# A change to a kernel

A Trainium2 kernel in raw Bass. Each change is traced through the code before it is run; then its result is given, and at the end why.

## The inputs

From the reference program:

~~~python
kernel_name = 'mk_prb_d1_jaxref_r8_938b06'
~~~

The reference program's inputs, by name, type and shape:

~~~text
L0_attn_x: float32 [16, 256, 128]
L0_attn_ln1_w: float32 [128]
L0_attn_ln1_b: float32 [128]
L0_attn_Wqk: float32 [32, 128]
L0_attn_bqk: float32 [32]
L0_attn_Wv: float32 [256, 128]
L0_attn_bv: float32 [256]
L0_attn_Wg: float32 [256, 128]
L0_attn_bg: float32 [256]
L0_attn_Wo: float32 [128, 256]
L0_attn_bo: float32 [128]
L0_attn_ln2_w: float32 [128]
L0_attn_ln2_b: float32 [128]
L0_attn_gamma: float32 [4, 32]
L0_attn_beta: float32 [4, 32]
L0_attn_pos_emb: float32 [65]
L0_ffn_W_r: float32 [128, 128]
L0_ffn_W_k: float32 [128, 128]
L0_ffn_W_v: float32 [128, 128]
L0_ffn_mu_r: float32 [128]
L0_ffn_mu_k: float32 [128]
~~~

## The kernel

This version passes the check below.

~~~python
from contextlib import ExitStack
import concourse.bass as bass
from concourse import mybir
ALU = mybir.AluOpType
ACT = mybir.ActivationFunctionType
F32 = mybir.dt.float32
F32R = mybir.dt.float32r
BF16 = mybir.dt.bfloat16
P = 128
SEQ = 256
D = 128
QK = 32
E = 256
EC = E // P
GROUP = 64
UNIT = 512
NB = UNIT // SEQ
NT = UNIT // P
MAX_REL = 32
EPS = 1e-5
W_QK, W_V, W_G, W_O, W_R, W_K, W_F = 0, 64, 320, 576, 832, 960, 1088
W_ALL = 1216
V_LN1W, V_LN1B, V_MUR, V_MUK, V_BG, V_BQK, V_HEADS = 0, 1, 2, 3, 4, 6, 7
V_ALL = 11
C_ID, C_ROPE, C_HEADEYE, C_MASK, C_SEL, C_SPLIT = 0, 128, 384, 416, 544, 672
C_ALL = 675
def block_kernel(nc, x, weights, vectors, bv, bo, ln2_w, ln2_b, pos_emb, consts, out):
    tokens = x.shape[0] * x.shape[1]
    units = tokens // UNIT
    assert x.shape[1] == SEQ and tokens % UNIT == 0 and units % 2 == 0 and units >= 4
    x_units = x.rearrange("(u b) (t p) d -> u p (b t) d", b=NB, p=P)
    out_units = out.rearrange("(u b) (t p) d -> u p (b t) d", b=NB, p=P)
    scratch = nc.dram_tensor("bias_rows", (GROUP, P), F32, kind="Internal").ap()
    with ExitStack() as ctx:
        def sb(name, shape, dt=F32):
            return ctx.enter_context(nc.sbuf_tensor(name, shape, dt))
        def sem(name):
            return ctx.enter_context(nc.semaphore(name))
        w = sb("w", [P, W_ALL])
        vec = sb("vec", [P, V_ALL])
        cst = sb("cst", [P, C_ALL])
        brow = sb("brow", [P, E + D])
        bhi = sb("bhi", [P, E + D], BF16)
        bmid = sb("bmid", [P, E + D], BF16)
        brest = sb("brest", [P, E + D])
        brest2 = sb("brest2", [P, E + D])
        bsum = sb("bsum", [P, E + D])
        bsum2 = sb("bsum2", [P, E + D])
        bv3 = sb("bv3", [P, 2, E], BF16)
        bo3 = sb("bo3", [P, NT, D], BF16)
        ones = sb("ones", [P, P], BF16)
        ln2w = sb("ln2w", [P, D])
        ln2b = sb("ln2b", [P, D])
        pos = sb("pos", [2 * MAX_REL + 1, 1])
        posb = sb("posb", [2 * MAX_REL + 1, GROUP])
        biasrow = sb("biasrow", [GROUP, P])
        bias = sb("bias", [P, P])
        heads = sb("heads", [P, 4 * QK])
        mhalf = sb("mhalf", [P, 2, NT])
        table = sb("table", [P, 1])
        wf = sb("wf", [P, D])
        wn = sb("wn", [P, W_O])
        whi = sb("whi", [P, W_O], F32R)
        wlo = sb("wlo", [P, W_O], F32R)
        ln1b_wide = sb("ln1b_wide", [P, P])
        pbias = sb("pbias", [P, EC + 1])
        X = [sb(f"X{p}", [P, NT, D]) for p in range(2)]
        st = sb("st", [P, NT, 6])
        mv = sb("mv", [P, NT, 2])
        var = sb("var", [P, 2, NT])
        rstd = sb("rstd", [P, 2, NT])
        shift1 = sb("shift1", [P, NT])
        xn = sb("xn", [P, NT, D])
        xa = sb("xa", [P, NT, D])
        xnT = sb("xnT", [P, NB, SEQ + 1])
        xhi = sb("xhi", [P, UNIT], F32R)
        xlo = sb("xlo", [P, UNIT], F32R)
        step = sb("step", [P, NB, SEQ])
        xr = sb("xr", [P, NB, SEQ])
        xk = sb("xk", [P, NB, SEQ])
        kr = sb("kr", [P, UNIT])
        kact = sb("kact", [P, UNIT])
        rt = sb("rt", [P, UNIT])
        ffn = sb("ffn", [P, UNIT])
        xb = sb("xb", [P, NT, D])
        rest = sb("rest", [P, UNIT])
        s = sb("s", [2 * QK, UNIT])
        Z = sb("Z", [P, NB, SEQ])
        hd = sb("hd", [P, UNIT])
        k = sb("k", [QK, UNIT])
        lk = sb("lk", [P, NT, QK])
        v = sb("v", [P, NT, E])
        g = [sb(f"g{p}", [P, EC, UNIT]) for p in range(2)]
        a1 = sb("a1", [P, NT, P])
        a2 = sb("a2", [P, NT, P])
        kv = sb("kv", [2 * QK, NB, E])
        gated = sb("gated", [P, EC, UNIT])
        st2 = sb("st2", [P, NT, 6])
        mv2 = sb("mv2", [P, NT, 2])
        var3 = sb("var3", [P, NT])
        rstd3 = sb("rstd3", [P, NT])
        o1 = sb("o1", [P, NT, D])
        Y = sb("Y", [P, NT, D])
        ps = ctx.enter_context(nc.psum_tensor("ps", [P, 8, 512], F32))
        ident = cst[:, C_ID:C_ID + P]
        rope = cst[:, C_ROPE:C_ROPE + SEQ]
        p_lk = p_kv = p_qk = ps[:, 0, :]
        p_heads = p_k = ps[:, 1, :]
        p_r = p_o = ps[:, 2, :]
        p_att = p_v = ps[:, 3:5, :]
        p_scores = p_ffn = ps[:, 5, :]
        p_xn, p_xa = ps[:, 6, :], ps[:, 7, :]
        p_posrow = ps[0:GROUP, 3, 0:P]
        p_g = ps[:, 6:8, :]
        w_loaded, vec_loaded, cst_loaded = sem("w_loaded"), sem("vec_loaded"), sem("cst_loaded")
        brow_loaded, ln2_loaded, pos_loaded = sem("brow_loaded"), sem("ln2_loaded"), sem("pos_loaded")
        biasrow_stored, bias_loaded = sem("biasrow_stored"), sem("bias_loaded")
        x_loaded = [sem(f"x_loaded{p}") for p in range(2)]
        y_stored = sem("y_stored")
        setup_dve, setup_pe, setup_pool = sem("setup_dve"), sem("setup_pe"), sem("setup_pool")
        split_step, posrow_ready, heads_built = sem("split_step"), sem("posrow_ready"), sem("heads_built")
        w_split, pbias_done, pbias_ready = sem("w_split"), sem("pbias_done"), sem("pbias_ready")
        stats_ready, aggr_ready, var_ready = sem("stats_ready"), sem("aggr_ready"), sem("var_ready")
        rstd_ready, shift1_ready = sem("rstd_ready"), sem("shift1_ready")
        xa_ready, xn_ready, xT_done = sem("xa_ready"), sem("xn_ready"), sem("xT_done")
        xaT_done = sem("xaT_done")
        xhi_ready, xlo_ready, xnT_ready = sem("xhi_ready"), sem("xlo_ready"), sem("xnT_ready")
        step_ready, mix_ready = sem("step_ready"), sem("mix_ready")
        qk_done, s_ready, Z_ready = sem("qk_done"), sem("s_ready"), sem("Z_ready")
        heads_done, lk_done = sem("heads_done"), sem("lk_done")
        heads_ready, lk_ready = sem("heads_ready"), sem("lk_ready")
        g_done, g_ready, v_done, v_ready = sem("g_done"), sem("g_ready"), sem("v_done"), sem("v_ready")
        scores_done, a1_ready, a2_ready = sem("scores_done"), sem("a1_ready"), sem("a2_ready")
        k_done, kr_ready, kact_ready = sem("k_done"), sem("kr_ready"), sem("kact_ready")
        r_done, rt_ready = sem("r_done"), sem("rt_ready")
        ffnv_done, ffn_ready, xb_ready, rest_ready = (
            sem("ffnv_done"), sem("ffn_ready"), sem("xb_ready"), sem("rest_ready"))
        kv_done, kv_ready = sem("kv_done"), sem("kv_ready")
        att_done, gated_ready, o_done = sem("att_done"), sem("gated_ready"), sem("o_done")
        stats3_ready, aggr3_ready, var3_ready, rstd3_ready, o1_ready, y_ready = (
            sem("stats3_ready"), sem("aggr3_ready"), sem("var3_ready"), sem("rstd3_ready"),
            sem("o1_ready"), sem("y_ready"))
        block = ctx.enter_context(nc.Block())
        def later(u):
            return not isinstance(u, int) or u > 0
        def pipeline(eng, first, slot, last=None):
            first()
            slot(0, 0, True)
            with eng.Fori(0, units // 2 - 1) as j:
                slot(j, 1, True)
                slot(j + 1, 0, True)
            slot(units // 2 - 1, 1, False)
            if last:
                last()
        def following(i, p):
            return (i, 1) if p == 0 else (i + 1, 0)
        @block.sync
        def _(sp):
            sp.dma_start(X[0][:], x_units[0]).then_inc(x_loaded[0], 16)
            sp.dma_start(w[:], weights).then_inc(w_loaded, 16)
            sp.dma_start(X[1][:], x_units[1]).then_inc(x_loaded[1], 16)
            sp.wait_ge(posrow_ready, 1)
            sp.dma_start(scratch, biasrow[:]).then_inc(biasrow_stored, 16)
            sp.wait_ge(biasrow_stored, 16)
            skewed = bass.AP(scratch.tensor, GROUP - 1, [[P - 1, GROUP], [1, GROUP]])
            sp.wait_ge(posrow_ready, 2)
            for h in range(P // GROUP):
                at = slice(h * GROUP, (h + 1) * GROUP)
                sp.dma_start(bias[at, at], skewed).then_inc(bias_loaded, 16)
            def slot(i, p, load):
                u = i * 2 + p
                if load:
                    sp.wait_ge(xa_ready, u + 1)
                    sp.wait_ge(xn_ready, u + 1)
                    sp.wait_ge(xb_ready, u + 1)
                    sp.dma_start(X[p][:], x_units[u + 2]).then_inc(x_loaded[p], 16)
                sp.wait_ge(y_ready, NT * (u + 1))
                sp.dma_start(out_units[u], Y[:]).then_inc(y_stored, 16)
            slot(0, 0, True)
            with sp.Fori(0, units // 2 - 2) as j:
                slot(j, 1, True)
                slot(j + 1, 0, True)
            slot(units // 2 - 2, 1, True)
            slot(units // 2 - 1, 0, False)
            slot(units // 2 - 1, 1, False)
            sp.wait_ge(y_stored, 16 * units)
        @block.gpsimd
        def _(pool):
            pool.memset(mhalf[:], -0.5).then_inc(setup_pool, 1)
            pool.memset(ones[:], 1.0).then_inc(setup_pool, 1)
            for b in range(NB):
                pool.memset(xnT[:, b, 0:1], 0.0).then_inc(setup_pool, 1)
            pool.wait_ge(setup_pool, 2 + NB)
            def rstds(n):
                pool.wait_ge(var_ready, 2 * (n + 1))
                if later(n):
                    pool.wait_ge(xa_ready, n)
                    pool.wait_ge(xn_ready, n)
                pool.tensor_tensor(rstd[:], var[:], mhalf[:], ALU.pow).then_inc(rstd_ready, 1)
            def first():
                rstds(0)
                pool.wait_ge(cst_loaded, 16)
                pool.wait_ge(vec_loaded, 16)
                for h in range(4):
                    pool.tensor_scalar(heads[:, h * QK:(h + 1) * QK], cst[:, C_HEADEYE:C_HEADEYE + QK],
                                       vec[:, V_HEADS + h:V_HEADS + h + 1], None, ALU.mult
                                       ).then_inc(heads_built, 1)
                for b in range(NB):
                    pool.tensor_copy(Z[:, b, :], rope).then_inc(heads_built, 1)
                pool.wait_ge(heads_built, 4 + NB)
            def slot(i, p, more):
                u = i * 2 + p
                pool.wait_ge(xnT_ready, u + 1)
                if later(u):
                    pool.wait_ge(mix_ready, 2 * u)
                pool.tensor_tensor(step[:], xnT[:, :, 1:SEQ + 1], xnT[:, :, 0:SEQ],
                                   ALU.subtract).then_inc(step_ready, 1)
                pool.wait_ge(s_ready, u + 1)
                if later(u):
                    pool.wait_ge(heads_done, u)
                pool.tensor_tensor(Z[0:2 * QK, :, :], s[:].rearrange("p (b n) -> p b n", b=NB),
                                   rope[0:2 * QK, :].unsqueeze(1).to_broadcast([2 * QK, NB, SEQ]),
                                   ALU.mult).then_inc(Z_ready, 1)
                if more:
                    rstds(u + 1)
                pool.wait_ge(ln2_loaded, 32)
                pool.wait_ge(x_loaded[p], 16 * (i + 1))
                if later(u):
                    pool.wait_ge(rest_ready, u)
                pool.tensor_tensor(xb[:], X[p][:], ln2b[:].unsqueeze(1).to_broadcast([P, NT, D]),
                                   ALU.add).then_inc(xb_ready, 1)
                if later(u):
                    rstd3s(u - 1)
                pool.wait_ge(kr_ready, u + 1)
                if later(u):
                    pool.wait_ge(ffnv_done, u)
                pool.tensor_tensor(kact[:], kr[:], kr[:], ALU.mult).then_inc(kact_ready, 1)
                pool.wait_ge(ffn_ready, u + 1)
                pool.wait_ge(xb_ready, u + 1)
                if later(u):
                    pool.wait_ge(y_ready, NT * u)
                pool.tensor_tensor(rest[:], ffn[:], xb[:].rearrange("p t d -> p (t d)"),
                                   ALU.add).then_inc(rest_ready, 1)
            def rstd3s(n):
                pool.wait_ge(var3_ready, n + 1)
                if later(n):
                    pool.wait_ge(y_ready, NT * n)
                pool.tensor_tensor(rstd3[:], var3[:], mhalf[:, 0, :], ALU.pow).then_inc(rstd3_ready, 1)
            def last():
                rstd3s(units - 1)
            pipeline(pool, first, slot, last)
        @block.vector
        def _(dve):
            def put(ins, n):
                ins.then_inc(split_step, 1)
                dve.wait_ge(split_step, n)
            def split_weights():
                dve.wait_ge(w_loaded, 16)
                dve.tensor_scalar(wn[:], w[:, 0:W_O], vec[:, V_LN1W:V_LN1W + 1], None, ALU.mult
                                  ).then_inc(w_split, 1)
                dve.wait_ge(w_split, 1)
                dve.tensor_copy(whi[:], wn[:]).then_inc(w_split, 1)
                dve.wait_ge(w_split, 2)
                dve.tensor_tensor(wlo[:], wn[:], whi[:].bitcast(F32), ALU.subtract
                                  ).then_inc(w_split, 1)
            def column_biases():
                dve.wait_ge(pbias_done, 2)
                dve.tensor_tensor(pbias[:], vec[:, V_BG:V_BG + EC + 1], p_scores[:, E:E + EC + 1],
                                  ALU.add).then_inc(pbias_ready, 1)
            def row_biases():
                dve.wait_ge(brow_loaded, 32)
                put(dve.tensor_tensor(brow[:, 0:E], brow[:, 0:E], p_v[:, 1, 0:E], ALU.add), 1)
                put(dve.tensor_copy(bhi[:], brow[:]), 2)
                put(dve.tensor_tensor(brest[:], brow[:], bhi[:], ALU.subtract), 3)
                put(dve.tensor_copy(bmid[:], brest[:]), 4)
                put(dve.tensor_tensor(brest2[:], brest[:], bmid[:], ALU.subtract), 5)
                split = cst[:, C_SPLIT:C_SPLIT + 3]
                put(dve.tensor_scalar(bsum[:], bhi[:], split[:, 0:1], None, ALU.mult), 6)
                put(dve.scalar_tensor_tensor(out=bsum2[:], in0=bmid[:], scalar=split[:, 1:2],
                                             in1=bsum[:], op0=ALU.mult, op1=ALU.add), 7)
                put(dve.scalar_tensor_tensor(out=bsum[:], in0=brest2[:], scalar=split[:, 2:3],
                                             in1=bsum2[:], op0=ALU.mult, op1=ALU.add), 8)
                dve.tensor_copy(bv3[:], bsum[:, 0:E].unsqueeze(1).to_broadcast([P, 2, E])
                                ).then_inc(setup_dve, 1)
                dve.tensor_copy(bo3[:], bsum[:, E:E + D].unsqueeze(1).to_broadcast([P, NT, D])
                                ).then_inc(setup_dve, 1)
                dve.tensor_scalar(wf[:], w[:, W_F:W_F + D], 0.5, None, ALU.mult).then_inc(setup_dve, 1)
            def wide_columns():
                dve.wait_ge(cst_loaded, 16)
                dve.wait_ge(vec_loaded, 16)
                dve.tensor_scalar(ln1b_wide[:], cst[:, C_ID:C_ID + P], 0.0,
                                  vec[:, V_LN1B:V_LN1B + 1], ALU.mult, ALU.add).then_inc(setup_dve, 1)
                dve.wait_ge(pos_loaded, 16)
                dve.tensor_scalar(posb[:], cst[0:2 * MAX_REL + 1, C_ID:C_ID + GROUP], 0.0,
                                  pos[:, 0:1], ALU.mult, ALU.add).then_inc(setup_dve, 1)
            def position_bias():
                dve.wait_ge(setup_pe, 1)
                dve.tensor_copy(biasrow[:], p_posrow).then_inc(posrow_ready, 1)
                dve.tensor_copy(bias[:], cst[:, C_MASK:C_MASK + P]).then_inc(posrow_ready, 1)
            def stats(i, p, n):
                dve.wait_ge(x_loaded[p], 16 * (i + 1))
                for t in range(NT):
                    dve.bn_stats(st[:, t, :], X[p][:, t, :]).then_inc(stats_ready, 1)
            def variances(n):
                for t in range(NT):
                    dve.bn_aggr(mv[:, t, :], st[:, t, :]).then_inc(aggr_ready, 1)
                dve.wait_ge(aggr_ready, NT * (n + 1))
                dve.tensor_scalar(var[:, 0, :], mv[:, :, 1], EPS, None, ALU.add
                                  ).then_inc(var_ready, 1)
                dve.tensor_scalar(var[:, 1, :], mv[:, :, 1], 1.0 + EPS, EPS * EPS, ALU.mult, ALU.add
                                  ).then_inc(var_ready, 1)
            def shift(n):
                dve.wait_ge(rstd_ready, n + 1)
                if later(n):
                    dve.wait_ge(xn_ready, n)
                dve.scalar_tensor_tensor(out=shift1[:], in0=mv[:, :, 0], scalar=-1.0,
                                         in1=rstd[:, 0, :], op0=ALU.mult, op1=ALU.mult
                                         ).then_inc(shift1_ready, 1)
            def norm_twice(p, n):
                dve.wait_ge(rstd_ready, n + 1)
                if later(n):
                    dve.wait_ge(xaT_done, n)
                for t in range(NT):
                    last = dve.tensor_scalar(xa[:, t, :], X[p][:, t, :], mv[:, t, 0:1],
                                             rstd[:, 1, t:t + 1], ALU.subtract, ALU.mult)
                last.then_inc(xa_ready, 1)
            def low_part(n):
                dve.wait_ge(xhi_ready, n + 1)
                if later(n):
                    dve.wait_ge(v_done, 2 * n)
                dve.tensor_tensor(xlo[:], p_xa, xhi[:].bitcast(F32), ALU.subtract
                                  ).then_inc(xlo_ready, 1)
            def mix(dst, mu):
                dve.scalar_tensor_tensor(out=dst[:], in0=step[:], scalar=vec[:, mu:mu + 1],
                                         in1=xnT[:, :, 0:SEQ], op0=ALU.mult, op1=ALU.add
                                         ).then_inc(mix_ready, 1)
            def linear_keys(n):
                dve.wait_ge(lk_done, n + 1)
                if later(n):
                    dve.wait_ge(kv_done, n)
                dve.tensor_copy(lk[:].rearrange("p t d -> p (t d)"), p_lk[:, 0:NT * QK]
                                ).then_inc(lk_ready, 1)
            def gate(p, n):
                for c in range(EC):
                    dve.wait_ge(g_ready, EC * n + c + 1)
                    if later(n):
                        dve.wait_ge(o_done, n)
                    dve.wait_ge(att_done, EC * n + c + 1)
                    dve.tensor_tensor(gated[:, c, :], p_att[:, c, :], g[p][:, c, :], ALU.mult
                                      ).then_inc(gated_ready, 1)
            def out_norm(n):
                dve.wait_ge(o_done, n + 1)
                for t in range(NT):
                    dve.bn_stats(st2[:, t, :], p_o[:, t * D:(t + 1) * D]).then_inc(stats3_ready, 1)
            def out_variances(n):
                for t in range(NT):
                    dve.bn_aggr(mv2[:, t, :], st2[:, t, :]).then_inc(aggr3_ready, 1)
                dve.wait_ge(aggr3_ready, NT * (n + 1))
                dve.tensor_scalar(var3[:], mv2[:, :, 1], EPS, None, ALU.add).then_inc(var3_ready, 1)
                for t in range(NT):
                    dve.scalar_tensor_tensor(out=o1[:, t, :], in0=p_o[:, t * D:(t + 1) * D],
                                             scalar=mv2[:, t, 0:1], in1=ln2w[:],
                                             op0=ALU.subtract, op1=ALU.mult).then_inc(o1_ready, 1)
            def output(n):
                dve.wait_ge(o1_ready, NT * (n + 1))
                dve.wait_ge(rest_ready, n + 1)
                if later(n):
                    dve.wait_ge(y_stored, 16 * n)
                dve.wait_ge(rstd3_ready, n + 1)
                for t in range(NT):
                    dve.scalar_tensor_tensor(out=Y[:, t, :], in0=o1[:, t, :],
                                             scalar=rstd3[:, t:t + 1], in1=rest[:, t * D:(t + 1) * D],
                                             op0=ALU.mult, op1=ALU.add).then_inc(y_ready, 1)
            def first():
                stats(0, 0, 0)
                dve.wait_ge(stats_ready, NT)
                variances(0)
                wide_columns()
                norm_twice(0, 0)
                shift(0)
                split_weights()
                low_part(0)
                column_biases()
                position_bias()
                row_biases()
            def slot(i, p, more):
                u = i * 2 + p
                if more:
                    ni, np_ = following(i, p)
                    stats(ni, np_, u + 1)
                if later(u):
                    gate(1 - p, u - 1)
                if more:
                    dve.wait_ge(stats_ready, NT * (u + 2))
                if later(u):
                    dve.wait_ge(r_done, u)
                dve.wait_ge(step_ready, u + 1)
                mix(xk, V_MUK)
                if more:
                    variances(u + 1)
                if later(u):
                    dve.wait_ge(ln2_loaded, 32)
                    out_norm(u - 1)
                    dve.wait_ge(stats3_ready, NT * u)
                mix(xr, V_MUR)
                if later(u):
                    out_variances(u - 1)
                if more:
                    shift(u + 1)
                dve.wait_ge(bias_loaded, 32)
                dve.wait_ge(scores_done, u + 1)
                dve.scalar_tensor_tensor(out=a1[:], in0=p_scores.rearrange("p (t j) -> p t j", t=NT),
                                         scalar=1.0 / GROUP,
                                         in1=bias[:].unsqueeze(1).to_broadcast([P, NT, P]),
                                         op0=ALU.mult, op1=ALU.add).then_inc(a1_ready, 1)
                linear_keys(u)
                if later(u):
                    dve.wait_ge(att_done, EC * u)
                dve.wait_ge(a1_ready, u + 1)
                dve.scalar_tensor_tensor(out=a2[:], in0=a1[:], scalar=0.0, in1=a1[:],
                                         op0=ALU.max, op1=ALU.mult).then_inc(a2_ready, 1)
                if later(u):
                    output(u - 1)
                if more:
                    norm_twice(np_, u + 1)
                dve.wait_ge(rt_ready, u + 1)
                if later(u):
                    dve.wait_ge(rest_ready, u)
                dve.wait_ge(ffnv_done, u + 1)
                dve.scalar_tensor_tensor(out=ffn[:], in0=rt[:], scalar=1.0, in1=p_ffn,
                                         op0=ALU.add, op1=ALU.mult).then_inc(ffn_ready, 1)
                if more:
                    low_part(u + 1)
            def last():
                n = units - 1
                gate(n % 2, n)
                out_norm(n)
                dve.wait_ge(stats3_ready, NT * units)
                out_variances(n)
                output(n)
            pipeline(dve, first, slot, last)
        @block.scalar
        def _(act):
            act.dma_start(cst[:], consts).then_inc(cst_loaded, 16)
            act.dma_start(vec[:], vectors).then_inc(vec_loaded, 16)
            act.dma_start(pos[:], pos_emb.unsqueeze(1)).then_inc(pos_loaded, 16)
            act.dma_start(brow[:, 0:E], bv.unsqueeze(0).to_broadcast([P, E])).then_inc(brow_loaded, 16)
            act.dma_start(brow[:, E:E + D], bo.unsqueeze(0).to_broadcast([P, D])).then_inc(brow_loaded, 16)
            act.dma_start(ln2w[:], ln2_w.unsqueeze(0).to_broadcast([P, D])).then_inc(ln2_loaded, 16)
            act.dma_start(ln2b[:], ln2_b.unsqueeze(0).to_broadcast([P, D])).then_inc(ln2_loaded, 16)
            act.wait_ge(setup_pool, 1)
            act.activation(table[:], mhalf[:, 0, 0:1], ACT.Silu)
            def norm(p, n):
                act.wait_ge(shift1_ready, n + 1)
                if later(n):
                    act.wait_ge(xT_done, n)
                for t in range(NT):
                    last = act.activation(xn[:, t, :], X[p][:, t, :], ACT.Identity,
                                          bias=shift1[:, t:t + 1], scale=rstd[:, 0, t:t + 1])
                last.then_inc(xn_ready, 1)
            def transposed(n):
                if later(n):
                    act.wait_ge(v_done, 2 * n)
                act.wait_ge(xaT_done, n + 1)
                act.activation(xhi[:], p_xa, ACT.Identity).then_inc(xhi_ready, 1)
                if later(n):
                    act.wait_ge(mix_ready, 2 * n)
                act.wait_ge(xT_done, n + 1)
                act.activation(xnT[:, :, 1:SEQ + 1], p_xn.rearrange("p (b n) -> p b n", b=NB),
                               ACT.Identity).then_inc(xnT_ready, 1)
            def silu_qk(n):
                act.wait_ge(qk_done, n + 1)
                if later(n):
                    act.wait_ge(Z_ready, n)
                act.activation(s[:], p_qk[0:2 * QK, :], ACT.Silu, bias=pbias[0:2 * QK, EC:EC + 1]
                               ).then_inc(s_ready, 1)
            def silu_gate(p, n):
                for c in range(EC):
                    act.wait_ge(g_done, EC * n + c + 1)
                    if c == 0 and later(n) and later(n - 1):
                        act.wait_ge(gated_ready, EC * (n - 1))
                    act.activation(g[p][:, c, :], p_g[:, c, :], ACT.Silu, bias=pbias[:, c:c + 1]
                                   ).then_inc(g_ready, 1)
            def move_heads(n):
                act.wait_ge(heads_done, n + 1)
                if later(n):
                    act.wait_ge(att_done, EC * n)
                act.activation(hd[:], p_heads, ACT.Identity).then_inc(heads_ready, 1)
                act.activation(k[:], p_heads[2 * QK:3 * QK, :], ACT.Identity).then_inc(heads_ready, 1)
            def silu_values(n):
                for h in range(2):
                    act.wait_ge(v_done, 2 * n + h + 1)
                    if later(n):
                        act.wait_ge(att_done, 2 * n)
                    act.activation(v[:, 2 * h:2 * h + 2, :].rearrange("p t e -> p (t e)"),
                                   p_v[:, h, :], ACT.Silu).then_inc(v_ready, 1)
            def first():
                norm(0, 0)
                transposed(0)
                act.wait_ge(pbias_ready, 1)
                silu_qk(0)
                silu_gate(0, 0)
                move_heads(0)
                silu_values(0)
            def slot(i, p, more):
                u = i * 2 + p
                if more:
                    ni, np_ = following(i, p)
                    act.wait_ge(x_loaded[np_], 16 * (ni + 1))
                    norm(np_, u + 1)
                act.wait_ge(k_done, u + 1)
                if later(u):
                    act.wait_ge(kact_ready, u)
                act.activation(kr[:], p_k, ACT.Relu).then_inc(kr_ready, 1)
                act.wait_ge(r_done, u + 1)
                if later(u):
                    act.wait_ge(ffn_ready, u)
                act.activation(rt[:], p_r, ACT.Tanh, scale=0.5).then_inc(rt_ready, 1)
                act.wait_ge(kv_done, u + 1)
                if later(u):
                    act.wait_ge(att_done, EC * u)
                for b in range(NB):
                    act.activation(kv[QK:2 * QK, b, :], p_kv[b * QK:(b + 1) * QK, 0:E],
                                   ACT.Identity, scale=1.0 / SEQ).then_inc(kv_ready, 1)
                if more:
                    transposed(u + 1)
                    silu_qk(u + 1)
                    silu_gate(1 - p, u + 1)
                    move_heads(u + 1)
                    silu_values(u + 1)
            pipeline(act, first, slot)
        @block.tensor
        def _(pe):
            pe.wait_ge(cst_loaded, 16)
            pe.wait_ge(setup_dve, 2)
            pe.matmul(p_posrow, posb[:], cst[0:2 * MAX_REL + 1, C_SEL:C_SEL + P],
                      start=True, stop=True).then_inc(setup_pe, 1)
            def ln1_biases():
                pe.wait_ge(w_loaded, 16)
                b = vec[:, V_LN1B:V_LN1B + 1]
                pe.matmul(p_v[:, 1, 0:E], ln1b_wide[:], w[:, W_V:W_V + E], start=True, stop=True
                          ).then_inc(pbias_done, 1)
                for c in range(EC):
                    pe.matmul(p_scores[:, E + c:E + c + 1], w[:, W_G + c * P:W_G + (c + 1) * P], b,
                              start=True, stop=True)
                pe.matmul(p_scores[:, E + EC:E + EC + 1], w[:, W_QK:W_QK + P], b,
                          start=True, stop=True).then_inc(pbias_done, 1)
            def tile(t):
                return slice(t * P, (t + 1) * P)
            def transposes(n, between=None):
                if later(n):
                    pe.wait_ge(g_ready, EC * n)
                pe.wait_ge(xa_ready, n + 1)
                for t in range(NT):
                    last = pe.transpose(p_xa[:, tile(t)], xa[:, t, :], ident)
                last.then_inc(xaT_done, 1)
                if between:
                    between()
                pe.wait_ge(xn_ready, n + 1)
                for t in range(NT):
                    last = pe.transpose(p_xn[:, tile(t)], xn[:, t, :], ident)
                last.then_inc(xT_done, 1)
            def project(dst, at):
                pe.matmul(dst, whi[:, at:at + P], xhi[:], start=True, stop=False)
                pe.matmul(dst, wlo[:, at:at + P], xhi[:], start=False, stop=False)
                return pe.matmul(dst, whi[:, at:at + P], xlo[:], start=False, stop=True)
            def project_qk(n):
                pe.wait_ge(xlo_ready, n + 1)
                if later(n):
                    pe.wait_ge(kv_ready, NB * n)
                project(p_qk, W_QK).then_inc(qk_done, 1)
            def project_gate(n):
                pe.wait_ge(xnT_ready, n + 1)
                for c in range(EC):
                    project(p_g[:, c, :], W_G + c * P).then_inc(g_done, 1)
            def rotary_heads(n):
                if later(n):
                    pe.wait_ge(kr_ready, n)
                pe.wait_ge(Z_ready, n + 1)
                pe.matmul(p_heads, heads[:], Z[:].rearrange("p b n -> p (b n)"), start=True, stop=True
                          ).then_inc(heads_done, 1)
            def project_values(n):
                if later(n):
                    pe.wait_ge(gated_ready, EC * n)
                wv = slice(W_V, W_V + E)
                for h in range(2):
                    pe.matmul(p_v[:, h, :], ones[:], bv3[:].rearrange("p a e -> p (a e)"),
                              start=True, stop=False, skip_group_check=True)
                    for t in range(2):
                        x = tile(2 * h + t)
                        dst = p_v[:, h, t * E:(t + 1) * E]
                        pe.matmul(dst, xhi[:, x], whi[:, wv], start=False, stop=False,
                                  skip_group_check=True)
                        pe.matmul(dst, xhi[:, x], wlo[:, wv], start=False, stop=False,
                                  skip_group_check=True)
                        last = pe.matmul(dst, xlo[:, x], whi[:, wv], start=False, stop=True,
                                         skip_group_check=True)
                    last.then_inc(v_done, 1)
            def linear_keys(n):
                for t in range(NT):
                    last = pe.transpose(p_lk[:, t * QK:(t + 1) * QK], hd[3 * QK:P, tile(t)],
                                        cst[3 * QK:P, C_ID + 3 * QK:C_ID + P])
                last.then_inc(lk_done, 1)
            def first():
                transposes(0, ln1_biases)
                pe.wait_ge(w_split, 3)
                project_qk(0)
                project_gate(0)
                pe.wait_ge(heads_built, 4 + NB)
                rotary_heads(0)
                pe.wait_ge(setup_pool, 2 + NB)
                pe.wait_ge(setup_dve, 5)
                project_values(0)
            def slot(i, p, more):
                u = i * 2 + p
                if later(u):
                    pe.wait_ge(ffn_ready, u)
                pe.wait_ge(heads_ready, 2 * (u + 1))
                for t in range(NT):
                    last = pe.matmul(p_scores[:, tile(t)], k[0:QK, tile(t)], hd[0:QK, tile(t)],
                                     start=True, stop=True)
                last.then_inc(scores_done, 1)
                linear_keys(u)
                pe.wait_ge(mix_ready, 2 * (u + 1))
                pe.matmul(p_k, w[:, W_K:W_K + D], xk[:].rearrange("p b n -> p (b n)"),
                          start=True, stop=True).then_inc(k_done, 1)
                if later(u):
                    pe.wait_ge(o1_ready, NT * u)
                for t in range(NT):
                    last = pe.matmul(p_r[:, tile(t)], xr[:].rearrange("p b n -> p (b n)")[:, tile(t)],
                                     w[:, W_R:W_R + D], start=True, stop=True)
                last.then_inc(r_done, 1)
                pe.wait_ge(v_ready, 2 * (u + 1))
                pe.wait_ge(lk_ready, u + 1)
                for t in range(2):
                    for b in range(NB):
                        last = pe.matmul(p_kv[b * QK:(b + 1) * QK, 0:E], lk[:, 2 * b + t, :],
                                         v[:, 2 * b + t, :], start=(t == 0), stop=(t == 1))
                last.then_inc(kv_done, 1)
                pe.wait_ge(a2_ready, u + 1)
                for c in range(EC):
                    for t in range(NT):
                        pe.matmul(p_att[:, c, tile(t)], v[:, t, c * P:(c + 1) * P], a2[:, t, :],
                                  start=(t == 0), stop=False, skip_group_check=True)
                pe.wait_ge(kact_ready, u + 1)
                for t in range(NT):
                    last = pe.matmul(p_ffn[:, tile(t)], kact[:, tile(t)], wf[:],
                                     start=True, stop=True)
                last.then_inc(ffnv_done, 1)
                if more:
                    transposes(u + 1)
                pe.wait_ge(kv_ready, NB * (u + 1))
                for c in range(EC):
                    for b in range(NB):
                        last = pe.matmul(p_att[:, c, b * SEQ:(b + 1) * SEQ],
                                         kv[QK:2 * QK, b, c * P:(c + 1) * P],
                                         hd[QK:2 * QK, b * SEQ:(b + 1) * SEQ],
                                         start=False, stop=True, skip_group_check=True)
                    last.then_inc(att_done, 1)
                if more:
                    project_qk(u + 1)
                    project_gate(u + 1)
                pe.wait_ge(rt_ready, u + 1)
                pe.matmul(p_o, ones[:], bo3[:].rearrange("p t d -> p (t d)"),
                          start=True, stop=False, skip_group_check=True)
                pe.wait_ge(gated_ready, EC * (u + 1))
                for t in range(NT):
                    for c in range(EC):
                        last = pe.matmul(p_o[:, tile(t)], gated[:, c, tile(t)],
                                         w[:, W_O + c * D:W_O + (c + 1) * D], start=False,
                                         stop=(c == EC - 1), skip_group_check=True)
                last.then_inc(o_done, 1)
                if more:
                    rotary_heads(u + 1)
                    project_values(u + 1)
            pipeline(pe, first, slot)
def constants():
    import numpy as np
    half = QK // 2
    c = np.zeros((P, C_ALL), np.float32)
    c[:, C_ID:C_ID + P] = np.eye(P)
    inv = np.float32(10000.0) ** (-np.arange(half, dtype=np.float32) / np.float32(half))
    angle = np.arange(SEQ, dtype=np.float32)[None, :] * inv.astype(np.float32)[:, None]
    cos, sin = np.cos(angle.astype(np.float64)), np.sin(angle.astype(np.float64))
    table = np.concatenate([cos, cos, -sin, sin])
    c[:, C_ROPE:C_ROPE + SEQ] = np.concatenate([table, table])
    c[:, C_HEADEYE:C_HEADEYE + QK] = np.tile(np.eye(QK), (4, 1))
    block = np.arange(P) // GROUP
    c[:, C_MASK:C_MASK + P] = np.where(block[:, None] == block[None, :], 0.0, -3e38)
    away = np.minimum(np.abs(np.arange(P) - (GROUP - 1)), MAX_REL)
    c[:, C_SEL:C_SEL + P] = np.arange(P)[:, None] == away[None, :]
    c[0:3, C_SPLIT:C_SPLIT + 3] = np.eye(3)
    return c
def kernel(L0_attn_x, L0_attn_ln1_w, L0_attn_ln1_b, L0_attn_Wqk, L0_attn_bqk, L0_attn_Wv, L0_attn_bv,
           L0_attn_Wg, L0_attn_bg, L0_attn_Wo, L0_attn_bo, L0_attn_ln2_w, L0_attn_ln2_b, L0_attn_gamma,
           L0_attn_beta, L0_attn_pos_emb, L0_ffn_W_r, L0_ffn_W_k, L0_ffn_W_v, L0_ffn_mu_r, L0_ffn_mu_k):
    import numpy as np
    import concourse.bacc as bacc
    from concourse.bass_utils import run_bass_kernel_spmd
    x = np.ascontiguousarray(L0_attn_x)
    half = QK // 2
    swap = np.r_[half:QK, 0:half]
    wo = np.asarray(L0_attn_Wo).T
    weights = np.concatenate(
        [L0_attn_Wqk.T, np.asarray(L0_attn_Wqk)[swap].T, L0_attn_Wv.T, L0_attn_Wg.T, wo[:P], wo[P:],
         L0_ffn_W_r.T, L0_ffn_W_k.T, L0_ffn_W_v.T], axis=1)
    vectors = np.zeros((P, V_ALL), np.float32)
    vectors[:, V_LN1W] = L0_attn_ln1_w
    vectors[:, V_LN1B] = L0_attn_ln1_b
    vectors[:, V_MUR] = L0_ffn_mu_r
    vectors[:, V_MUK] = L0_ffn_mu_k
    vectors[:, V_BG:V_BG + EC] = np.asarray(L0_attn_bg).reshape(EC, P).T
    bqk, gamma, beta = np.asarray(L0_attn_bqk), np.asarray(L0_attn_gamma), np.asarray(L0_attn_beta)
    vectors[0:2 * QK, V_BQK] = np.concatenate([bqk, bqk[swap]])
    vectors[:, V_HEADS:V_HEADS + 4] = np.concatenate([gamma.T, gamma.T[swap], beta.T, beta.T[swap]])
    ins = {
        "x": x, "weights": np.ascontiguousarray(weights), "vectors": vectors,
        "bv": np.ascontiguousarray(L0_attn_bv), "bo": np.ascontiguousarray(L0_attn_bo),
        "ln2_w": np.ascontiguousarray(L0_attn_ln2_w), "ln2_b": np.ascontiguousarray(L0_attn_ln2_b),
        "pos_emb": np.ascontiguousarray(L0_attn_pos_emb), "consts": constants(),
    }
    nc = bacc.Bacc("TRN2", target_bir_lowering=False, num_devices=1)
    args = {name: nc.dram_tensor(f"in_{name}", a.shape, mybir.dt.from_np(a.dtype),
                                 kind="ExternalInput").ap() for name, a in ins.items()}
    out = nc.dram_tensor("out_y", x.shape, F32, kind="ExternalOutput").ap()
    block_kernel(nc, out=out, **args)
    r = run_bass_kernel_spmd(nc, [{f"in_{name}": a for name, a in ins.items()}], core_ids=[0])
    return r.results[0]["out_y"]
~~~

## The check

Each version is built for the chip and then run in the instruction-level simulator with its race detector on. The run must end, and the outputs must be finite and agree with the reference within bounds. A version can fail by a data race, a semaphore race, a deadlock, NaN or inf, wrong values, a read of memory that it has not written, or a refusal by the build. The simulator fills memory that was never written with NaN and refuses most reads of bytes that still belong to an earlier tile. The race detector takes semaphore waits and drains, with what follows from them, as order. Queue order serves between TensorE's matmuls and transposes, except in the row-tile case below; on another engine it does not order a compute instruction's write after an earlier compute instruction's read, whatever the distance. It also counts as data races, when nothing orders them, two engines on one PSUM bank and 32-partition quadrant, reads included; two matmuls from different row tiles of one tiling mode into one bank and quadrant; and two Pool instructions in which different Q7 cores both read or both write the same 16 partitions, the cores being counted from each operand's start partition. A wait on an engine's compute instruction covers its earlier compute instructions. Most reads of SBUF or PSUM bytes last written under another tensor's name are refused, padding included.

## Change 1, to the kernel above

~~~diff
--- before.py
+++ after.py
@@ -13,6 +13,7 @@
 E = 256
 EC = E // P
 GROUP = 64
+HG = P // GROUP
 UNIT = 512
 NB = UNIT // SEQ
 NT = UNIT // P
@@ -22,8 +23,8 @@
 W_ALL = 1216
 V_LN1W, V_LN1B, V_MUR, V_MUK, V_BG, V_BQK, V_HEADS = 0, 1, 2, 3, 4, 6, 7
 V_ALL = 11
-C_ID, C_ROPE, C_HEADEYE, C_MASK, C_SEL, C_SPLIT = 0, 128, 384, 416, 544, 672
-C_ALL = 675
+C_ID, C_ROPE, C_HEADEYE, C_SEL, C_SPLIT = 0, 128, 384, 416, 544
+C_ALL = 547
 def block_kernel(nc, x, weights, vectors, bv, bo, ln2_w, ln2_b, pos_emb, consts, out):
     tokens = x.shape[0] * x.shape[1]
     units = tokens // UNIT
@@ -54,7 +55,7 @@
         pos = sb("pos", [2 * MAX_REL + 1, 1])
         posb = sb("posb", [2 * MAX_REL + 1, GROUP])
         biasrow = sb("biasrow", [GROUP, P])
-        bias = sb("bias", [P, P])
+        bias = sb("bias", [P, GROUP])
         heads = sb("heads", [P, 4 * QK])
         mhalf = sb("mhalf", [P, 2, NT])
         table = sb("table", [P, 1])
@@ -87,13 +88,14 @@
         s = sb("s", [2 * QK, UNIT])
         Z = sb("Z", [P, NB, SEQ])
         hd = sb("hd", [P, UNIT])
-        k = sb("k", [QK, UNIT])
+        k = sb("k", [2 * QK, UNIT])
         lk = sb("lk", [P, NT, QK])
         v = sb("v", [P, NT, E])
         g = [sb(f"g{p}", [P, EC, UNIT]) for p in range(2)]
-        a1 = sb("a1", [P, NT, P])
+        a1 = sb("a1", [P, NT, GROUP])
         a2 = sb("a2", [P, NT, P])
-        kv = sb("kv", [2 * QK, NB, E])
+        kvs = sb("kvs", [3 * QK, NB, E], F32R)
+        lqs = sb("lqs", [3 * QK, UNIT], F32R)
         gated = sb("gated", [P, EC, UNIT])
         st2 = sb("st2", [P, NT, 6])
         mv2 = sb("mv2", [P, NT, 2])
@@ -135,7 +137,8 @@
         r_done, rt_ready = sem("r_done"), sem("rt_ready")
         ffnv_done, ffn_ready, xb_ready, rest_ready = (
             sem("ffnv_done"), sem("ffn_ready"), sem("xb_ready"), sem("rest_ready"))
-        kv_done, kv_ready = sem("kv_done"), sem("kv_ready")
+        kv_done, kvh_ready, kv_ready = sem("kv_done"), sem("kvh_ready"), sem("kv_ready")
+        lq_ready = sem("lq_ready")
         att_done, gated_ready, o_done = sem("att_done"), sem("gated_ready"), sem("o_done")
         stats3_ready, aggr3_ready, var3_ready, rstd3_ready, o1_ready, y_ready = (
             sem("stats3_ready"), sem("aggr3_ready"), sem("var3_ready"), sem("rstd3_ready"),
@@ -163,10 +166,8 @@
             sp.dma_start(scratch, biasrow[:]).then_inc(biasrow_stored, 16)
             sp.wait_ge(biasrow_stored, 16)
             skewed = bass.AP(scratch.tensor, GROUP - 1, [[P - 1, GROUP], [1, GROUP]])
-            sp.wait_ge(posrow_ready, 2)
-            for h in range(P // GROUP):
-                at = slice(h * GROUP, (h + 1) * GROUP)
-                sp.dma_start(bias[at, at], skewed).then_inc(bias_loaded, 16)
+            for h in range(HG):
+                sp.dma_start(bias[h * GROUP:(h + 1) * GROUP, :], skewed).then_inc(bias_loaded, 16)
             def slot(i, p, load):
                 u = i * 2 + p
                 if load:
@@ -190,7 +191,8 @@
             pool.memset(ones[:], 1.0).then_inc(setup_pool, 1)
             for b in range(NB):
                 pool.memset(xnT[:, b, 0:1], 0.0).then_inc(setup_pool, 1)
-            pool.wait_ge(setup_pool, 2 + NB)
+            pool.memset(a2[:], 0.0).then_inc(setup_pool, 1)
+            pool.wait_ge(setup_pool, 3 + NB)
             def rstds(n):
                 pool.wait_ge(var_ready, 2 * (n + 1))
                 if later(n):
@@ -223,6 +225,12 @@
                                    ALU.mult).then_inc(Z_ready, 1)
                 if more:
                     rstds(u + 1)
+                pool.wait_ge(rstd_ready, u + 2 if more else u + 1)
+                pool.wait_ge(Z_ready, u + 1)
+                pool.wait_ge(heads_ready, 4 * (u + 1))
+                pool.tensor_tensor(lqs[QK:2 * QK, :], hd[0:QK, :], lqs[0:QK, :].bitcast(F32),
+                                   ALU.subtract).then_inc(lq_ready, 1)
+                pool.wait_ge(lq_ready, u + 1)
                 pool.wait_ge(ln2_loaded, 32)
                 pool.wait_ge(x_loaded[p], 16 * (i + 1))
                 if later(u):
@@ -296,7 +304,6 @@
             def position_bias():
                 dve.wait_ge(setup_pe, 1)
                 dve.tensor_copy(biasrow[:], p_posrow).then_inc(posrow_ready, 1)
-                dve.tensor_copy(bias[:], cst[:, C_MASK:C_MASK + P]).then_inc(posrow_ready, 1)
             def stats(i, p, n):
                 dve.wait_ge(x_loaded[p], 16 * (i + 1))
                 for t in range(NT):
@@ -340,6 +347,15 @@
                     dve.wait_ge(kv_done, n)
                 dve.tensor_copy(lk[:].rearrange("p t d -> p (t d)"), p_lk[:, 0:NT * QK]
                                 ).then_inc(lk_ready, 1)
+            def low_kv(n):
+                for b in range(NB):
+                    if later(n):
+                        dve.wait_ge(att_done, EC * n)
+                    dve.wait_ge(kvh_ready, NB * n + b + 1)
+                    dve.scalar_tensor_tensor(out=kvs[2 * QK:3 * QK, b, :],
+                                             in0=p_kv[2 * b * QK:(2 * b + 1) * QK, 0:E],
+                                             scalar=1.0 / SEQ, in1=kvs[0:QK, b, :].bitcast(F32),
+                                             op0=ALU.mult, op1=ALU.subtract).then_inc(kv_ready, 1)
             def gate(p, n):
                 for c in range(EC):
                     dve.wait_ge(g_ready, EC * n + c + 1)
@@ -409,20 +425,25 @@
                     shift(u + 1)
                 dve.wait_ge(bias_loaded, 32)
                 dve.wait_ge(scores_done, u + 1)
-                dve.scalar_tensor_tensor(out=a1[:], in0=p_scores.rearrange("p (t j) -> p t j", t=NT),
-                                         scalar=1.0 / GROUP,
-                                         in1=bias[:].unsqueeze(1).to_broadcast([P, NT, P]),
+                dve.scalar_tensor_tensor(out=a1[:], scalar=1.0 / GROUP,
+                                         in0=p_scores[:, 0:NT * GROUP].rearrange(
+                                             "p (t j) -> p t j", t=NT),
+                                         in1=bias[:].unsqueeze(1).to_broadcast([P, NT, GROUP]),
                                          op0=ALU.mult, op1=ALU.add).then_inc(a1_ready, 1)
                 linear_keys(u)
                 if later(u):
                     dve.wait_ge(att_done, EC * u)
                 dve.wait_ge(a1_ready, u + 1)
-                dve.scalar_tensor_tensor(out=a2[:], in0=a1[:], scalar=0.0, in1=a1[:],
-                                         op0=ALU.max, op1=ALU.mult).then_inc(a2_ready, 1)
+                for h in range(HG):
+                    at = slice(h * GROUP, (h + 1) * GROUP)
+                    dve.scalar_tensor_tensor(out=a2[at, :, at], in0=a1[at, :, :], scalar=0.0,
+                                             in1=a1[at, :, :], op0=ALU.max, op1=ALU.mult
+                                             ).then_inc(a2_ready, 1)
                 if later(u):
                     output(u - 1)
                 if more:
                     norm_twice(np_, u + 1)
+                low_kv(u)
                 dve.wait_ge(rt_ready, u + 1)
                 if later(u):
                     dve.wait_ge(rest_ready, u)
@@ -486,7 +507,10 @@
                 if later(n):
                     act.wait_ge(att_done, EC * n)
                 act.activation(hd[:], p_heads, ACT.Identity).then_inc(heads_ready, 1)
-                act.activation(k[:], p_heads[2 * QK:3 * QK, :], ACT.Identity).then_inc(heads_ready, 1)
+                act.activation(k[QK:2 * QK, :], p_heads[2 * QK:3 * QK, :], ACT.Identity).then_inc(heads_ready, 1)
+                for r in (0, 2):
+                    act.activation(lqs[r * QK:(r + 1) * QK, :], p_heads[0:QK, :], ACT.Identity
+                                   ).then_inc(heads_ready, 1)
             def silu_values(n):
                 for h in range(2):
                     act.wait_ge(v_done, 2 * n + h + 1)
@@ -520,8 +544,8 @@
                 if later(u):
                     act.wait_ge(att_done, EC * u)
                 for b in range(NB):
-                    act.activation(kv[QK:2 * QK, b, :], p_kv[b * QK:(b + 1) * QK, 0:E],
-                                   ACT.Identity, scale=1.0 / SEQ).then_inc(kv_ready, 1)
+                    act.activation(kvs[0:2 * QK, b, :], p_kv[2 * b * QK:2 * (b + 1) * QK, 0:E],
+                                   ACT.Identity, scale=1.0 / SEQ).then_inc(kvh_ready, 1)
                 if more:
                     transposed(u + 1)
                     silu_qk(u + 1)
@@ -608,19 +632,23 @@
                 project_gate(0)
                 pe.wait_ge(heads_built, 4 + NB)
                 rotary_heads(0)
-                pe.wait_ge(setup_pool, 2 + NB)
+                pe.wait_ge(setup_pool, 3 + NB)
                 pe.wait_ge(setup_dve, 5)
                 project_values(0)
             def slot(i, p, more):
                 u = i * 2 + p
                 if later(u):
                     pe.wait_ge(ffn_ready, u)
-                pe.wait_ge(heads_ready, 2 * (u + 1))
-                for t in range(NT):
-                    last = pe.matmul(p_scores[:, tile(t)], k[0:QK, tile(t)], hd[0:QK, tile(t)],
-                                     start=True, stop=True)
+                pe.wait_ge(heads_ready, 4 * u + 2)
+                for t in range(NT):
+                    for h in range(HG):
+                        x = slice(t * P + h * GROUP, t * P + (h + 1) * GROUP)
+                        last = pe.matmul(p_scores[h * GROUP:(h + 1) * GROUP,
+                                                  t * GROUP:(t + 1) * GROUP],
+                                         k[QK:2 * QK, x], hd[QK:2 * QK, x], start=True, stop=True)
                 last.then_inc(scores_done, 1)
                 linear_keys(u)
+                pe.wait_ge(heads_ready, 4 * (u + 1))
                 pe.wait_ge(mix_ready, 2 * (u + 1))
                 pe.matmul(p_k, w[:, W_K:W_K + D], xk[:].rearrange("p b n -> p (b n)"),
                           start=True, stop=True).then_inc(k_done, 1)
@@ -634,10 +662,11 @@
                 pe.wait_ge(lk_ready, u + 1)
                 for t in range(2):
                     for b in range(NB):
-                        last = pe.matmul(p_kv[b * QK:(b + 1) * QK, 0:E], lk[:, 2 * b + t, :],
-                                         v[:, 2 * b + t, :], start=(t == 0), stop=(t == 1))
+                        for r in (2 * b, 2 * b + 1):
+                            last = pe.matmul(p_kv[r * QK:(r + 1) * QK, 0:E], lk[:, 2 * b + t, :],
+                                             v[:, 2 * b + t, :], start=(t == 0), stop=(t == 1))
                 last.then_inc(kv_done, 1)
-                pe.wait_ge(a2_ready, u + 1)
+                pe.wait_ge(a2_ready, HG * (u + 1))
                 for c in range(EC):
                     for t in range(NT):
                         pe.matmul(p_att[:, c, tile(t)], v[:, t, c * P:(c + 1) * P], a2[:, t, :],
@@ -649,12 +678,13 @@
                 last.then_inc(ffnv_done, 1)
                 if more:
                     transposes(u + 1)
+                pe.wait_ge(lq_ready, u + 1)
                 pe.wait_ge(kv_ready, NB * (u + 1))
                 for c in range(EC):
                     for b in range(NB):
                         last = pe.matmul(p_att[:, c, b * SEQ:(b + 1) * SEQ],
-                                         kv[QK:2 * QK, b, c * P:(c + 1) * P],
-                                         hd[QK:2 * QK, b * SEQ:(b + 1) * SEQ],
+                                         kvs[:, b, c * P:(c + 1) * P],
+                                         lqs[:, b * SEQ:(b + 1) * SEQ],
                                          start=False, stop=True, skip_group_check=True)
                     last.then_inc(att_done, 1)
                 if more:
@@ -685,8 +715,6 @@
     table = np.concatenate([cos, cos, -sin, sin])
     c[:, C_ROPE:C_ROPE + SEQ] = np.concatenate([table, table])
     c[:, C_HEADEYE:C_HEADEYE + QK] = np.tile(np.eye(QK), (4, 1))
-    block = np.arange(P) // GROUP
-    c[:, C_MASK:C_MASK + P] = np.where(block[:, None] == block[None, :], 0.0, -3e38)
     away = np.minimum(np.abs(np.arange(P) - (GROUP - 1)), MAX_REL)
     c[:, C_SEL:C_SEL + P] = np.arange(P)[:, None] == away[None, :]
     c[0:3, C_SPLIT:C_SPLIT + 3] = np.eye(3)
@@ -712,7 +740,8 @@
     vectors[:, V_BG:V_BG + EC] = np.asarray(L0_attn_bg).reshape(EC, P).T
     bqk, gamma, beta = np.asarray(L0_attn_bqk), np.asarray(L0_attn_gamma), np.asarray(L0_attn_beta)
     vectors[0:2 * QK, V_BQK] = np.concatenate([bqk, bqk[swap]])
-    vectors[:, V_HEADS:V_HEADS + 4] = np.concatenate([gamma.T, gamma.T[swap], beta.T, beta.T[swap]])
+    heads = np.concatenate([gamma.T, gamma.T[swap], beta.T, beta.T[swap]])
+    vectors[:, V_HEADS:V_HEADS + 4] = heads[:, [1, 0, 2, 3]]
     ins = {
         "x": x, "weights": np.ascontiguousarray(weights), "vectors": vectors,
         "bv": np.ascontiguousarray(L0_attn_bv), "bo": np.ascontiguousarray(L0_attn_bo),
~~~

### Trace

1. The hunks in order.
- `HG` = 2. `C_MASK` goes; `C_SEL` is 416, `C_SPLIT` 544, `C_ALL` 547.
- `bias` is [128,64], `k` [64,512], `a1` [128,4,64]. `kv` gives way to `kvs` [96,2,256] F32R, and `lqs` [96,512] F32R is new.
- Semaphores `kvh_ready` and `lq_ready` are new.
- SP: `posrow_ready` wait for 2 removed; two 64-row loads of `bias`.
- Pool: memset of `a2`, total 3+NB; a subtract into `lqs[32:64]` with waits.
- DVE: mask copy removed; `low_kv` added; `a1` narrowed; `a2` in two blocks, two increments.
- ACT: `k` at partitions 32:64, two `lqs` copies, `heads_ready` 4 per unit; `kvs[0:64]` increments `kvh_ready`.
- PE: scores in eight 64x64 products, waits 4u+2 and 4(u+1), `p_kv` in four quadrants, `a2_ready` times HG, K=96 linear product.
- Host: head columns permuted [1,0,2,3].

2. Constants. `C_SEL:C_SEL+P` is 416:544 and `C_SPLIT` takes 544:547. These match the slices in `constants()`.

3. Head order. Rows 0:32 now hold old head 1 (linear q), 32:64 old head 0 (quadratic q), 64:96 quadratic k, 96:128 linear k. Scores use `hd[QK:2*QK]`, the linear part uses `lqs` from `p_heads[0:QK]`, and keys still come from `hd[3*QK:P]`. The pairing is kept.

4. Is `bias` complete without the mask? The two DMAs cover rows 0:64 and 64:128, all 64 columns. The source index is 128j + (63 - j + i), column at most 126. The wait `biasrow_stored` 16 covers the scratch, and the deleted wait guarded only the deleted copy. DVE waits `bias_loaded` 32.

5. Scores. For t, h the output is rows 64h:64h+64, columns 64t:64t+64 of bank 5, 256 columns in all. `a1` reads `p_scores[:, 0:256]`. Operands both start at partition 32 with K=32, so all eight use one row tile; two column tiles may share a bank, as the Trainium skill's PSUM page says. Each product has start and stop, so a cleared written-bit loses nothing. Bank 5 was last read by `ffn`, covered by `ffn_ready` u; the later ffn matmuls wait for `a2_ready`, after the `a1` read.

6. `a2` off-diagonal blocks. Formerly relu of about -3e38 gave 0; now Pool's memset gives 0 and nothing else writes there. Pool increments: mhalf, ones, two for xnT, a2 = 5 = 3+NB. Is DVE's first block write ordered after it? Pool waits 5 before `step`, and DVE waits `step_ready` 1 earlier in slot 0. PE waits 5 itself. Later trips: `att_done` 2u precedes the rewrite. The count is 2 per unit; PE waits 2(u+1).

7. Could `a1`(u+1) overwrite while the second `a2` block of u still reads it? DVE waits `scores_done` u+2, which PE issues after waiting `a2_ready` 2(u+1), so both reads are complete.

8. `heads_ready`: hd, k, lqs row 0, lqs row 64. Unit 0 gives 1..4, unit 1 5..8. Scores wait 2, then 6: hd and k done. `p_k` rewrites bank 1 only after `heads_ready` 4(u+1), once ACT's last read of it is complete. All increments are ACT's, so no other increment can satisfy a wait.

9. `p_kv`. Rows r = 0..3 for b = 0,1 fill quadrants 0..3, K=128, M=32, t=0 starts each quadrant, t=1 adds. Different quadrants do not clear each other. `lk_ready` covers the earlier DVE read of bank 0 over all partitions.

10. ACT and DVE in bank 0 together? ACT b=0 reads 0:64, b=1 reads 64:128. DVE b=0 waits `kvh_ready` 2n+1 and reads quadrant 0 while ACT may be in 2 and 3: disjoint. DVE b=1 waits 2n+2. The next PE write, `project_qk`, waits `kv_ready` 2(u+1), which implies both readers.

11. `low_kv` operands: one PSUM and one SBUF input, output at 64, 32 partitions. There is one SBUF tensor input, so the mismatched-quadrant rule has no pair. Out = p_kv/256 - hi. All rows of `kvs` and `lqs` are written as F32R. The sum over 96 rows is hi·hi + hi_kv·lo_q + lo_kv·hi_q; only lo·lo is lost, which is tiny.

12. Reuse of `kvs` and `lqs`. ACT and DVE each wait `att_done` 2n before writing `kvs`. `att_done` follows `kv_ready`, so DVE's read of the high rows is finished. For `lqs`, `move_heads(n)` waits `att_done` 2n, and PE waited `lq_ready` n before that, so Pool's read of `hd` and `lqs` is covered. Pool's write for n waits `heads_ready` 4(n+1), hence after PE's reads for n-1. PE's reads of the ACT rows follow its own `heads_ready` wait.

13. Pool cores. The subtract writes partitions 32:64 by cores 0 and 1, while full-width writes use cores 2 and 3 there. Before it stand `rstd_ready` u+2 (u+1 on the last unit) and `Z_ready` u+1. Counts: `rstds(0)` gives 1 and slot u gives u+2, so the latest Pool instruction is complete in both cases, and it covers `step` and the previous `rest`. After it stands `lq_ready` u+1, before `xb`. Inputs start at partition 0, cores 0 and 1 in natural place.

14. Deadlock, u=0: Pool waits `heads_ready` 4. It needs PE `rotary_heads(0)`, which needs `Z_ready` 1, already issued. `rstds(1)` needs `var_ready` 4, which DVE reaches after `step_ready` 1. Middle u: `move_heads(u)` needs PE's output product of u-1, which needs `gate(u-1)` on DVE. DVE's preceding `stats(u+1)` needs the load SP gates by `xb_ready` u, from Pool slot u-1. None needs Pool's `xb(u)` or later.

15. `low_kv(u)` before `ffn`: it needs ACT's kv copies, then `kv_done`, whose `lk_ready` DVE gave earlier, and `rt`, needing `ffn_ready` u only. PE's transposes need `norm_twice(u+1)`, placed before `low_kv`. PE's ffn product needs `kact`, whose `rstd3s(u-1)` rests on `var3_ready`, also earlier. On the last unit `more` is false and `low_kv` still runs before `last()`.

16. Row tiles. The K=96 product spans the array like the K=128 products into banks 3 and 4. `linear_keys` at row 96 writes bank 0 and scores at row 32 write bank 5: no shared bank.

17. Weighing: no fault found. The riskiest new access is Pool's write of `lqs[32:64]` by shifted cores; `pool.wait_ge(rstd_ready, u + 2 if more else u + 1)` and `pool.wait_ge(lq_ready, u + 1)` close it. Some doubt remains about builder rules on 32x64 tiles and mixed-partition operands, on which the Trainium skill does not say more. The forecast is a pass.

Verdict before the run: it passes the check (chance of passing: 84 in 100).

### Result

The version passed the check.

## Why change 1 passed

A near version failed with a data race:

~~~text
RaceCondition: Serialization hazard (Pool instruction with Q7 core 2 writing SBUF partitions 32-47 then Pool instruction with Q7 core 0 writing SBUF partitions 32-47): the earlier instruction is Pool instruction #20 and engine Pool is only synchronized with Pool instructions through #19 when the current instruction issues; two Q7 cores both reading, or both writing, the same 16 SBUF partitions at the same time can corrupt data and hang the Pool engine (seen on trn2 hardware). Make the Pool engine wait for the earlier instruction's completion before it issues the current one.
Earlier instruction:
[cut]
~~~

From that version to this one:

~~~diff
--- before.py
+++ after.py
@@ -226,7 +226,10 @@
                 if more:
                     rstds(u + 1)
+                pool.wait_ge(rstd_ready, u + 2 if more else u + 1)
+                pool.wait_ge(Z_ready, u + 1)
                 pool.wait_ge(heads_ready, 4 * (u + 1))
                 pool.tensor_tensor(lqs[QK:2 * QK, :], hd[0:QK, :], lqs[0:QK, :].bitcast(F32),
                                    ALU.subtract).then_inc(lq_ready, 1)
+                pool.wait_ge(lq_ready, u + 1)
                 pool.wait_ge(ln2_loaded, 32)
                 pool.wait_ge(x_loaded[p], 16 * (i + 1))
@@ -646,4 +649,5 @@
                 last.then_inc(scores_done, 1)
                 linear_keys(u)
+                pe.wait_ge(heads_ready, 4 * (u + 1))
                 pe.wait_ge(mix_ready, 2 * (u + 1))
                 pe.matmul(p_k, w[:, W_K:W_K + D], xk[:].rearrange("p b n -> p (b n)"),
~~~

The tightest place is Pool's `tensor_tensor(lqs[QK:2 * QK, :], ...)`. Its output starts at partition 32, so core 0 writes partitions 32-47, which core 2 writes in a full-width Pool instruction. Settled fact: cores are counted from each operand's start. The message adds the rule that the earlier instruction must be complete before the current one issues.

Without its new waits, the near version still had `pool.wait_ge(heads_ready, 4 * (u + 1))`. That covers the Z product, because ACT's copies follow `heads_done` and PE had waited for `Z_ready`. It does not cover `rstds(u + 1)`, issued between them. The message says Pool was synchronized only through #19 while #20 had core 2 writing 32-47. Instruction #20 is likely that `rstd` pow; the pair's text is cut.

`pool.wait_ge(rstd_ready, u + 2 if more else u + 1)` closes this: slot 0 waits for 2, the count `rstds(1)` gives. On the last unit no new pow is issued, and `Z_ready` u+1 covers the newest Pool instruction. On the far side, `pool.wait_ge(lq_ready, u + 1)` keeps full-width `xb` from starting core 2 on 32-47 while core 0 still writes them. Dropping that wait alone was not run.

The trace in hindsight. The forecast was right. Step 13 decided it: it found the shifted cores, checked `rstd_ready` at u+2 and u+1, and placed `lq_ready` before `xb`. Step 15 is false in saying `rt` is "needing `ffn_ready` u only": ACT also has `act.wait_ge(r_done, u + 1)`. PE's `r_done` u+1 in turn needs `o1_ready` 4u, which `out_variances(u - 1)` gives before `low_kv(u)`, so no cycle follows. The build and the simulator pass settle step 17's doubt about builder rules on the small tiles and mixed start partitions; they settle nothing about the chip.

To carry over. When a Pool instruction is added whose output starts at a partition other than its full-width neighbours', map the cores from each operand's start and check a completion wait on both sides, counting the newest Pool instruction in first, middle and last trips.
